# A change to a kernel

A Trainium2 kernel in raw Bass. Each change is traced through the code before it is run; then its result is given, and at the end why.

## The kernel

This version passes the check below. Parts that the changes do not touch are left out, as marked.

~~~python
from contextlib import ExitStack
import numpy as np
import concourse.bass as bass
from concourse import mybir
F32 = mybir.dt.float32
I32 = mybir.dt.int32
U32 = mybir.dt.uint32
BF16 = mybir.dt.bfloat16
ALU = mybir.AluOpType
ACT = mybir.ActivationFunctionType
AX = mybir.AxisListType.X
P = 128
D = 192
HI, LO = 128, 64
S = 256
CT = 4
# ... lines 17 to 29 left out
def wait(eng, sem, value):
    if isinstance(value, int) and value <= 0:
        return
    eng.wait_ge(sem, value)
def build(nc, tokens, embedding, pos_enc, w_uv_d, w_z_d, w_o_d, gain_d, vec_d, bout, w_qkv_d, b_qkv_d, w_out_d,
          b_out_d, w_ffn_d, b_ffn_d, rope_d, out):
    L = w_uv_d.shape[1]
    V = embedding.shape[0]
    NT = tokens.shape[0]
    NCH = NT // CT
    ITEMS = L * NCH
    FIRST = 4
    with ExitStack() as ctx:
        def sb(name, shape, dt=F32):
            return ctx.enter_context(nc.sbuf_tensor(name, shape, dt))
        def ps(name):
            return ctx.enter_context(nc.psum_tensor(name, [P, 512], F32))
        def sem(name):
            return ctx.enter_context(nc.semaphore(name))
        vec = sb("vec", [P, L, 2, NV])
        gain = sb("gain", [P, L, 3, 2])
        bo_row = sb("bo_row", [P, L, D])
        pos = sb("pos", [P, 2, D])
        ident = sb("ident", [P, P])
# ... lines 54 to 60 stand in the diff
        w_ffn_words = sb("w_ffn_words", [P, 2, D // 4], I32)
        w_ffn = sb("w_ffn", [P, 2, D], BF16)
# ... lines 63 to 65 left out
        identr = sb("identr", [P, P], F32R)
        tok_i = sb("tok_i", [NT, P], I32)
        tok_f = sb("tok_f", [NT, P])
        tok_n = sb("tok_n", [NT, P])
# ... lines 70 to 75 stand in the diff
        raw_uv = sa("raw_uv", [P, 3, UV_COLS])
        raw_z = sa("raw_z", [P, 2, Z_COLS])
        gain_rows = sa("gain_rows", [P, 2, P])
# ... lines 79 to 82 left out
        w_o = sa("w_o", [P, L, 2, D])
# ... lines 84 to 104 left out
        cb_l = sa("cb_l", [LO, 2, 2, S])
# ... lines 106 to 114 left out
        v_aug = sb("v_aug", [P, 2, 2, H, 2 * DH])
        probs = sb("probs", [P, 2, 2, 4 * S])
# ... lines 117 to 124 stand in the diff
        or_t = sb("or_t", [P, 2 * S])
        xn2 = sb("xn2", [P, 2, D])
# ... lines 127 to 131 left out
        rstd2 = sb("rstd2", [P, 4])
        y_out = sb("y_out", [P, 2, 2, D])
        (B_UH, B_VH, B_UVL, B_ZH, B_ZCL, B_BH, B_BL, B_CH) = [ps(f"bank{i}") for i in range(8)]
# ... lines 135 to 151 left out
        s_layer = [sem(f"s_layer{l}") for l in range(L)]
        gain_spread = sem("gain_spread")
        means_done = sem("means_done")
        w_centred = sem("w_centred")
# ... lines 156 to 161 stand in the diff
        ln_step = sem("ln_step")
        rstd_ready = sem("rstd_ready")
# ... lines 164 to 176 left out
        sv_ready = sem("sv_ready")
# ... lines 178 to 189 left out
        x_updated = sem("x_updated")
        s_out = [sem(f"s_out{k}") for k in range(2)]
# ... lines 192 to 202 stand in the diff
        def tile_of(c, k):
            return bass.ds((c * CT + k) * D, D)
        def steps(eng, step):
            LEAD = 6
            for l in range(L):
                for k in range(LEAD):
                    m = l * NCH + k
                    step(lambda lag, m=m: item(m - lag), l, k)
                last = NCH - (4 if l == 0 else 2)
                with eng.Fori(0, (last - LEAD) // 2) as j:
                    for s in range(2):
                        base = LEAD + s
                        step(lambda lag, l=l, base=base, j=j: (
                            l * NCH + base - lag + 2 * j, l, base - lag + 2 * j, (base - lag) % 2), l, None)
                for m in range(l * NCH + last, (l + 1) * NCH):
                    step(lambda lag, m=m: item(m - lag), l, m - l * NCH)
            for m in range(ITEMS, ITEMS + 4):
                step(lambda lag, m=m: item(m - lag), L, m - ITEMS)
        def item(n):
            return (n, n // NCH, n % NCH, n % 2) if 0 <= n < ITEMS else None
        def first_of_layer(it):
            return isinstance(it[0], int) and it[2] == 0
# ... lines 225 to 230 stand in the diff
        LEAD2 = 10
# ... lines 232 to 242 left out
        def rows_of(n, k):
# ... lines 244 to 251 stand in the diff
        @block.sync
        def _(sp):
            sp.dma_start(tok_i[:], tokens).then_inc(s_tok, 16)
            sp.dma_start(pos[:], pos_enc.rearrange("(h p) d -> p h d", p=P)).then_inc(s_pos, 16)
            sp.dma_start(gain[:], gain_d).then_inc(s_w, 16)
            sp.dma_start(vec[:], vec_d).then_inc(s_w, 16)
            def layer_loads(l):
                wait(sp, w_split, 4 * l)
                sp.dma_start(raw_uv[:], w_uv_d[:, l]).then_inc(s_layer[l], 16)
                sp.dma_start(raw_z[:], w_z_d[:, l]).then_inc(s_layer[l], 16)
            layer_loads(0)
            for n in range(2):
                sp.wait_ge(s_emb[n], 16 * CT)
            sp.dma_start(w_o[:], w_o_d).then_inc(s_wo, 16)
# ... lines 266 to 272 stand in the diff
            sp.dma_start(b_out[:], b_out_d.broadcast_to([P, D])).then_inc(s_w2, 16)
            sp.dma_start(b_ffn[:], b_ffn_d.broadcast_to([P, D])).then_inc(s_w2, 16)
# ... lines 275 to 280 stand in the diff
                    n, s = it
                    wait(sp, mt_saved, n + 1)
                    for j in range(2):
                        sp.dma_start(q_t[HS * j + AUG:HS * j + AUG + 1, s, :, :].bitcast(F32),
                                     mx_t[j * H // 2:(j + 1) * H // 2, s, :].bitcast(F32)).then_inc(mt_placed[s], 16)
                it = at(7)
                if it is not None:
                    n, s = it
                    wait(sp, y_ready, n + 1)
                    sp.dma_start(out.rearrange("b (k p) d -> b p k d", p=P)[n], y_out[:, s]).then_inc(s_out[s], 16)
            steps2(sp, step)
# ... lines 292 to 298 stand in the diff
            pool.wait_ge(s_ident, 1)
            nc.gpsimd.affine_select(out=ident[:], in_=ident[:], compare_op=ALU.not_equal, fill=1.0, base=0,
                                    pattern=[[-1, P]], channel_multiplier=1).then_inc(s_ident, 1)
            nc.gpsimd.memset(ones[:], 1.0).then_inc(s_ones, 1)
            def index(n, c, s):
                e = n if isinstance(n, int) and n < FIRST else s
                if not isinstance(n, int) or n >= FIRST:
                    wait(pool, x_loaded, n - 1)
                    wait(pool, s_idx4, n)
                nc.gpsimd.tensor_copy(idx4[:, e, :], idx[:, bass.ds(c * CT, CT)]).then_inc(s_idx4, 1)
            def gather(n, c, s):
                e = n if isinstance(n, int) and n < FIRST else s
                for k in range(CT):
                    nc.gpsimd.indirect_dma_start(
                        out=emb[:, e, k * D:(k + 1) * D], out_offset=None, in_=embedding,
                        in_offset=bass.IndirectOffsetOnAxis(ap=idx4[:, e, k:k + 1], axis=0)).then_inc(s_emb[e], 16)
# ... lines 315 to 317 left out
            for n in range(FIRST):
                wait(pool, s_idx4, n + 1)
                gather(n, n, n % 2)
                if n == 1:
# ... lines 322 to 324 left out
                    nc.gpsimd.memset(sv_l[LO:P], 0.0).then_inc(s_zero, 1)
                    pool.wait_ge(s_zero, 4)
                    nc.gpsimd.memset(hc_l[LO:P], 0.0).then_inc(s_zero, 1)
                    pool.wait_ge(s_zero, 5)
            LN = 6
            def inverse_deviation(it):
# ... lines 331 to 340 left out
                nc.gpsimd.tensor_tensor(a, y, y, ALU.mult).then_inc(ln_step, 1)
                wait(pool, ln_step, LN * n + 3)
                nc.gpsimd.tensor_tensor(a, a, ve, ALU.mult).then_inc(ln_step, 1)
                wait(pool, ln_step, LN * n + 4)
                nc.gpsimd.tensor_tensor(a, a, const[:, 1, :], ALU.mult).then_inc(ln_step, 1)
# ... lines 346 to 348 left out
                nc.gpsimd.tensor_tensor(rstd[:, s, :], y, a, ALU.mult).then_inc(rstd_ready, 1)
            def bias_rows(it):
# ... lines 351 to 353 left out
                if n == 0 if isinstance(n, int) else False:
                    pool.wait_ge(s_wo, 16 * (1 + L))
# ... lines 356 to 369 left out
            pool.wait_ge(s_w2, W2_ALL)
# ... lines 371 to 376 left out
            def add_rows(n, bias, sem_):
                r = x[:, bass.ds(n * 2 * D, 2 * D)].rearrange("p (k d) -> p k d", d=D)
                nc.gpsimd.tensor_tensor(r, r, bias[:][:, None, :].broadcast_to([P, 2, D]), ALU.add).then_inc(sem_, 1)
            def inverse_deviation2(m):
                if isinstance(m, int) and m >= SEQ + 6:
                    return
                ve, y, a = lnt2[:, 0, :], lnt2[:, 1, :], lnt2[:, 2, :]
                wait(pool, var2_ready, m + 2)
                wait(pool, xn1_ready, min(m, SEQ) if isinstance(m, int) else m)
                wait(pool, xn2_ready, m - 6)
                nc.gpsimd.tensor_tensor(ve, mv2[:, :, 1], const[:, 0, :], ALU.add).then_inc(ln2_step, 1)
                wait(pool, ln2_step, LN * m + 1)
                nc.gpsimd.tensor_tensor(y, ve, const[:, 1, :], ALU.pow).then_inc(ln2_step, 1)
                wait(pool, ln2_step, LN * m + 2)
                nc.gpsimd.tensor_tensor(a, y, y, ALU.mult).then_inc(ln2_step, 1)
                wait(pool, ln2_step, LN * m + 3)
                nc.gpsimd.tensor_tensor(a, a, ve, ALU.mult).then_inc(ln2_step, 1)
                wait(pool, ln2_step, LN * m + 4)
                nc.gpsimd.tensor_tensor(a, a, const[:, 1, :], ALU.mult).then_inc(ln2_step, 1)
                wait(pool, ln2_step, LN * m + 5)
# ... lines 397 to 403 stand in the diff
                    wait(pool, v_saved, n + 1)
                    wait(pool, av_done, 3 * (n - 1))
                    nc.gpsimd.tensor_tensor(
# ... lines 407 to 413 stand in the diff
                    for t in range(2):
                        wait(pool, qk_saved, 2 * n + t + 1)
                        wait(pool, roped, 4 * n + 2 * t)
                        w = qk_rows[:, s, t].rearrange("p (h i d) -> p h i d", i=2, d=DH // 2)[:, :, :, 0:R]
                        for i in range(2):
                            nc.gpsimd.tensor_tensor(rot[:, 0, :, i, :], w[:, :, 1 - i, :],
                                                    rope[:, 1, t, i, :][:, None, :].broadcast_to([P, 2 * H, R]), ALU.mult)
                        nc.gpsimd.tensor_tensor(rot[:, 1], w,
                                                rope[:, 0, t][:, None, :, :].broadcast_to([P, 2 * H, 2, R]),
                                                ALU.mult).then_inc(roped, 1)
                        wait(pool, roped, 4 * n + 2 * t + 1)
# ... lines 425 to 430 stand in the diff
                                qk_rows[:, s, t, o * D:(o + 1) * D].rearrange("p (h d) -> p h d", d=DH),
                                parts[:, s, t, o, :, 0:DH].bitcast(F32), ALU.subtract)
                        last.then_inc(parts_ready, 1)
# ... lines 434 to 440 stand in the diff
                    n, s = it
# ... lines 442 to 445 left out
        def _(pe):
            pe.wait_ge(s_ident, 2)
            pe.wait_ge(s_tokstep, 4)
            nc.tensor.transpose(B_ZH[:, 0:NT], tok_n[:], ident[0:NT, 0:NT]).then_inc(s_tokT, 1)
# ... lines 450 to 452 left out
            def means(l):
# ... lines 454 to 462 left out
                last.then_inc(means_done, 1)
            def uv_product(l, col, out):
                c, s = slice(col, col + HI), l % 2
                passes = ((w_uv[:, s, 0, c], ht[0]), (w_uv[:, s, 1, c], ht[1]), (w_uv[:, s, 2, c], ht[2]),
# ... lines 467 to 470 left out
            def z_product(l, col, b, out):
                c, s = slice(col, col + HI), l % 2
                passes = ((w_z[:, s, 0, c], ucr_h), (w_z[:, s, 1, c], ucr_l), (w_z[:, s, 0, c], ucr_r),
# ... lines 474 to 477 left out
            def uv(it, centred):
# ... lines 479 to 484 left out
                wait(pe, sv_ready, n)
# ... lines 486 to 489 left out
                uv_product(l, UV_V, B_VH).then_inc(uv_done, 1)
# ... lines 491 to 514 left out
            def rows(it):
# ... lines 516 to 518 left out
                if first_of_layer(it) and l == 0:
                    pe.wait_ge(s_wo, 16 * (1 + L))
                wait(pe, sv_ready, n + 1)
# ... lines 522 to 531 left out
                for k in range(CT):
                    tk = slice(k * P, (k + 1) * P)
# ... lines 534 to 537 left out
            def b_c(it):
                if it is None:
                    return
                n, l, c, s = it
                wait(pe, ht_ready, ahead(n, 3))
# ... lines 543 to 550 stand in the diff
                rows(at(4))
                b_c(at(3))
# ... lines 553 to 571 stand in the diff
                                     start=(k == 0), stop=False, skip_group_check=True)
                for k in range(2):
                    last = nc.tensor.matmul(dst[:, k * D:(k + 1) * D], turned[0:LO, S + k * P:S + (k + 1) * P],
                                            w[0:LO, 1, cols], start=False, stop=True, skip_group_check=True)
                return last
            def turn_heads(it, g):
# ... lines 578 to 580 left out
                wait(pe, parts_ready, 2 * (n + 1))
# ... lines 582 to 587 left out
            def scores(it, g):
# ... lines 589 to 591 left out
                wait(pe, tr_saved, 6 * n + g + 1)
# ... lines 593 to 627 left out
            def turn_max(it):
                if it is None:
                    return
                n, s = it
                wait(pe, max_done, 6 * (n + 1))
# ... lines 633 to 655 stand in the diff
                n, s = it
                wait(pe, ot_saved, n + 1)
                for g in range(3):
                    last = nc.tensor.transpose(B_OR[t][:, g * P:(g + 1) * P], o_t[:, g * S + t * P:g * S + (t + 1) * P],
                                               ident[:])
                last.then_inc(or_done, 1)
            def turn_o(it):
# ... lines 663 to 666 left out
                rows_turned(o_rows, B_OTT, ident[:]).then_inc(ott_done, 1)
            def project_o(it):
# ... lines 669 to 672 left out
                both_rows_times(or_t, w_out, slice(0, D), B_WO).then_inc(wo_done, 1)
            def turn_xq(it):
# ... lines 675 to 678 left out
                rows_turned(xq, B_XT.bitcast(BF16), identb[:]).then_inc(xt_done, 1)
            def feed_forward(it):
# ... lines 681 to 684 left out
                both_rows_times(xq_t, w_ffn, slice(0, D), B_FF).then_inc(ff_done, 1)
            def emptied(at, lag, sem_, count, add):
                it = at(lag)
                if it is not None:
                    wait(pe, sem_, count * it[0] + add)
            def step2(at):
                for g in range(6):
# ... lines 692 to 697 stand in the diff
                    scores_t(at(4), g)
                    scores(at(3) if g == 0 else at(2), (g - 1) % 6)
                    if g == 2:
                        emptied(at, 2, tr_saved, 6, 2)
                        turn_back(at(5), 0)
                    elif g == 3:
                        emptied(at, 2, tr_saved, 6, 3)
                        turn_back(at(5), 1)
                        emptied(at, 5, ot_saved, 1, 1)
                        turn_xq(at(7))
# ... lines 708 to 714 stand in the diff
                        emptied(at, 8, xt_saved, 1, 1)
                    if g % 2 == 0:
# ... lines 717 to 723 stand in the diff
                    elif g == 2:
                        emptied(at, 5, o_ready, 2, 1)
                        project_qk(at(1), 1)
                    elif g == 3:
                        emptied(at, 5, o_ready, 2, 2)
                        project_v(at(1))
                    elif g == 5:
                        emptied(at, 5, x1_ready, 1, 1)
# ... lines 732 to 734 left out
        def _(act):
            act.wait_ge(s_ident, 2)
            act.activation(identr[:], ident[:], ACT.Identity).then_inc(s_identr, 1)
# ... lines 738 to 740 left out
            def round_weights(l):
                s = l % 2
                wait(act, c_done, (l - 1) * NCH)
                act.wait_ge(s_layer[l], W_LAYER)
                for k in range(2):
                    act.activation(w_z[:, s, k, :], raw_z[:, k, :], ACT.Identity).then_inc(w_rounded, 1)
                act.wait_ge(w_centred, 3 * (l + 1))
                for k in range(3):
                    act.activation(w_uv[:, s, k, :], raw_uv[:, k, :], ACT.Identity).then_inc(w_rounded, 1)
            def v(l, part, which):
                return vec[:, l, part, which:which + 1]
            def save_u(it, part):
# ... lines 753 to 755 left out
                if part:
                    wait(act, ul_done, n + 1)
                    wait(act, taps, 6 * n)
                    act.activation(u_l[:, :, 3:3 + S], B_UVL[0:LO, :].rearrange("p (b t) -> p b t", b=2), ACT.Identity,
                                   bias=v(l, 1, V_BU)[0:LO]).then_inc(u_saved, 1)
# ... lines 761 to 765 left out
            def first_tap(it, part):
# ... lines 767 to 769 left out
                if part:
                    wait(act, uc_ready, n - 1)
                    wait(act, inp_step, 2 * (n - 1))
                    act.activation(uc_l[:, s], B_UVL[0:LO, :].rearrange("p (b t) -> p b t", b=2), ACT.Identity,
                                   scale=v(l, 1, V_W3)[0:LO], bias=v(l, 1, V_CB)[0:LO]).then_inc(tap_first_l, 1)
# ... lines 775 to 777 left out
            def decay(it):
# ... lines 779 to 789 left out
                act.activation(cb_l[:, s], B_ZCL[LO:P, :].rearrange("p (b t) -> p b t", b=2), ACT.Identity,
                               bias=v(l, 1, V_BC)[LO:P]).then_inc(decay_ready, 1)
# ... lines 792 to 820 left out
            def gates(it):
# ... lines 822 to 827 left out
                act.activation(sv_l[0:LO, s, :], B_UVL[LO:P, :], ACT.Sigmoid,
                               bias=v(l, 1, V_BV)[LO:P]).then_inc(sv_ready, 1)
            round_weights(0)
            def step(at, l, k):
# ... lines 832 to 838 left out
                round_uc(at(2))
# ... lines 840 to 845 stand in the diff
            act.activation(w_ffn[:, 0, :], w_ffn_words[:, 0, :].bitcast(I8), ACT.Identity)
            act.activation(w_ffn[0:LO, 1, :], w_ffn_words[0:LO, 1, :].bitcast(I8), ACT.Identity)
            act.activation(identb[:], ident[:], ACT.Identity).then_inc(s_const, 1)
            def turned(src, dst, t_sem, n, done):
# ... lines 850 to 855 stand in the diff
                n, s = it
# ... lines 857 to 862 left out
            def save_heads(it, g):
# ... lines 864 to 869 left out
                act.activation(k_t[:, s, g, :], B_HEADS[g][:, S:2 * S], ACT.Identity).then_inc(tr_saved, 1)
            def high_parts(it, t):
# ... lines 872 to 874 left out
                wait(act, roped, 4 * n + 2 * t + 2)
# ... lines 876 to 881 left out
                last.then_inc(hi_ready, 1)
            def save_max(it):
# ... lines 884 to 888 left out
                act.activation(mx_t[:, s, :], B_MT[0:H, 0:S], ACT.Identity, scale=-1.0).then_inc(mt_saved, 1)
            def save_o(it):
# ... lines 891 to 894 left out
                act.activation(o_t[:, 0:2 * S], B_OT[:], ACT.Identity)
                act.activation(o_t[:, 2 * S:3 * S], B_OT2[:, 0:S], ACT.Identity).then_inc(ot_saved, 1)
# ... lines 897 to 902 stand in the diff
                        turned(B_OTT, or_t, ott_done, at(5)[0], ott_saved)
                    save_heads(at(2), g)
# ... lines 905 to 911 stand in the diff
                        high_parts(at(1), 0)
# ... lines 913 to 916 left out
        def _(dve):
# ... lines 918 to 922 left out
            nc.vector.tensor_scalar(tok_n[:], tok_f[:], 0.0, float(V), ALU.is_lt, ALU.mult).then_inc(s_tokstep, 1)
# ... lines 924 to 931 left out
            nc.vector.tensor_scalar(vec[:, :, :, V_BD], vec[:, :, :, V_BD], -1.0, None, ALU.mult).then_inc(s_nbd, 1)
            def v(l, part, which):
                return vec[:, l, part, which:which + 1]
            def spread_gain(l):
                wait(dve, means_done, l)
                for k in range(2):
                    nc.vector.tensor_scalar(gain_rows[:, k, :], gain[:, l, k, 0:1].broadcast_to([P, P]), 1.0 / D, None,
                                            ALU.mult).then_inc(gain_spread, 1)
            def centre_weights(l):
                dve.wait_ge(means_done, l + 1)
                for k in range(3):
                    nc.vector.scalar_tensor_tensor(out=raw_uv[:, k, :], in0=raw_uv[:, k, :], scalar=gain[:, l, k, 0:1],
                                                   in1=B_VH[:, 0:UV_COLS], op0=ALU.mult,
                                                   op1=ALU.subtract).then_inc(w_centred, 1)
# ... lines 946 to 952 left out
                for part, rows in ((0, whole), (1, low)):
                    b = v(l, part, V_CB)[rows]
                    last = nc.vector.scalar_tensor_tensor(out=b, in0=v(l, part, V_BU)[rows], scalar=v(l, part, V_W3)[rows],
                                                          in1=b, op0=ALU.mult, op1=ALU.add)
                last.then_inc(w_biased, 1)
            def split_weights(l):
                s = l % 2
                dve.wait_ge(w_rounded, 5 * (l + 1))
                for k in range(2):
                    nc.vector.tensor_tensor(w_z_rest[:, s, k, :], raw_z[:, k, :], w_z[:, s, k, :].bitcast(F32),
                                            ALU.subtract).then_inc(w_split, 1)
# ... lines 964 to 969 stand in the diff
                wait(dve, s_emb[e], 16 * CT if isinstance(n, int) and n < FIRST else 8 * CT * (n - s))
                nc.vector.tensor_tensor(
                    x[:, bass.ds(c * CT * D, CT * D)].rearrange("p (b h d) -> p b (h d)", b=2, h=2),
                    emb[:, e, :].rearrange("p (b h d) -> p b (h d)", b=2, h=2),
                    pos[:].rearrange("p h d -> p (h d)")[:, None, :].broadcast_to([P, 2, 2 * D]),
                    ALU.add).then_inc(x_loaded, 1)
            def rows_there(it):
# ... lines 977 to 979 left out
                wait(dve, x_loaded, n + 1 if l == 0 else 0)
                wait(dve, x_updated, n - NCH + 1 if l > 0 else 0)
# ... lines 982 to 1012 left out
            def other_taps(it, ks):
# ... lines 1014 to 1016 left out
                for k in ks:
                    for part in (1, 0):
                        if k == 0:
                            wait(dve, tap_first_l if part else tap_first_h, n + 1)
                        else:
                            wait(dve, taps, 6 * n + 2 * (k - 1) + 2 - part)
# ... lines 1023 to 1025 left out
                        nc.vector.scalar_tensor_tensor(out=uc, in0=uk, scalar=w[0:LO] if part else w, in1=uc,
                                                       op0=ALU.mult, op1=ALU.add).then_inc(taps, 1)
            def rest_of_uc(it, part):
# ... lines 1029 to 1031 left out
                wait(dve, uc_rounded, 2 * n + 2 - part)
                if part == 0:
                    nc.vector.tensor_tensor(ucr_r[:, s, :], uc_h[:, s].rearrange("p b t -> p (b t)"),
                                            ucr_h[:, s, :].bitcast(F32), ALU.subtract).then_inc(uc_ready, 1)
# ... lines 1036 to 1038 left out
            def recurrence(it):
# ... lines 1040 to 1043 left out
                nc.vector.scalar_tensor_tensor(out=inp_h[:], in0=B_BH[:].rearrange("p (b t) -> p b t", b=2),
                                               scalar=v(l, 0, V_BB), in1=uc_h[:, s], op0=ALU.add,
                                               op1=ALU.mult).then_inc(inp_step, 1)
                nc.vector.scalar_tensor_tensor(out=inp_l[:], in0=B_BL[0:LO, :].rearrange("p (b t) -> p b t", b=2),
                                               scalar=v(l, 1, V_BB)[0:LO], in1=uc_l[:, s], op0=ALU.add,
                                               op1=ALU.mult).then_inc(inp_step, 1)
# ... lines 1050 to 1064 left out
                nc.vector.scalar_tensor_tensor(out=hc_h[:], in0=B_CH[:], scalar=v(l, 0, V_BC),
                                               in1=hs_h[:].rearrange("p b t -> p (b t)"), op0=ALU.add,
                                               op1=ALU.mult).then_inc(hc_step, 1)
                wait(dve, scan_step, 2 * n + 2)
                nc.vector.tensor_tensor(hc_l[0:LO, :], cb_l[:, s].rearrange("p b t -> p (b t)"),
                                        hs_l[:].rearrange("p b t -> p (b t)"), ALU.mult).then_inc(hc_step, 1)
# ... lines 1071 to 1076 left out
            def residual(it):
# ... lines 1078 to 1082 left out
                for k in (2, 3, 0, 1):
                    xt = x[:, tile_of(c, k)]
                    last = nc.vector.scalar_tensor_tensor(out=xt, in0=B_O[k // 2][:, (k % 2) * D:(k % 2 + 1) * D],
                                                          scalar=ysb[:, s, k:k + 1], in1=xt, op0=ALU.mult, op1=ALU.add)
# ... lines 1087 to 1095 left out
            centre_weights(0)
            split_weights(0)
# ... lines 1098 to 1103 stand in the diff
                recurrence(at(4))
                rows_there(at(-1))
# ... lines 1106 to 1112 left out
                rest_of_uc(at(2), 0)
                save_y(at(4))
# ... lines 1115 to 1120 stand in the diff
            dve.wait_ge(s_const, 7)
            dve.wait_ge(s_w2, W2_ALL)
            dve.wait_ge(x_updated, ITEMS)
            nc.vector.memset(mv2[:], 1.0).then_inc(var2_ready, 1)
            def norm_statistics(first, second):
                for it, k0 in ((first, 0), (second, 2)):
                    if it is not None:
                        for k in range(2):
                            last = nc.vector.bn_stats(st2[:, k0 + k, :], x[:, rows_of(it[0], k)])
                last.then_inc(stats2_done, 1)
            def norm_variances(first, second):
                for it, k0 in ((first, 0), (second, 2)):
# ... lines 1133 to 1135 left out
                last.then_inc(var2_ready, 1)
            def norm_rows(m, it, k0, dst, done):
                if it is None:
                    return
                n, s = it
                wait(dve, rstd2_ready, m + 1)
                for k in range(2):
# ... lines 1143 to 1148 stand in the diff
                n, s = it
                wait(dve, s_done, 6 * n + g + 1)
# ... lines 1151 to 1155 left out
            def save_qk(it, t):
# ... lines 1157 to 1159 left out
                wait(dve, qk_done, 2 * n + t + 1)
                wait(dve, parts_ready, 2 * (n - 1))
                nc.vector.tensor_tensor(qk_rows[:, s, t, :], B_QK[t][:, 0:2 * D], b_qkv[:, 0:2 * D], ALU.add
                                        ).then_inc(qk_saved, 1)
            def save_v(it):
# ... lines 1165 to 1167 left out
                wait(dve, v_done, n + 1)
                wait(dve, v_placed, n - 1)
                nc.vector.tensor_copy(v_rows[:, s].rearrange("p t d -> p (t d)"), B_V[:, 0:2 * D]).then_inc(v_saved, 1)
# ... lines 1171 to 1182 left out
            def add_attention(it):
# ... lines 1184 to 1189 left out
                nc.vector.tensor_tensor(r, B_WO[:, 0:2 * D], r, ALU.add).then_inc(x1_ready, 1)
            def quantise(it, k):
# ... lines 1192 to 1194 left out
                if k == 0:
                    wait(dve, xn2_ready, n + 1)
                    nc.vector.tensor_scalar(xn2[:], xn2[:], 50.0, ROUND, ALU.mult, ALU.add).then_inc(q_step, 1)
# ... lines 1198 to 1201 left out
                else:
                    wait(dve, q_step, 2 * n + 2)
                    wait(dve, xt_done, n)
                    nc.vector.tensor_scalar(xq[:], xn2[:], ROUND, None, ALU.subtract).then_inc(xq_ready, 1)
# ... lines 1206 to 1215 left out
            def step2(at):
                m, first, second = at(None), at(0), at(6)
                norm = first is not None or second is not None
                if second is not None:
                    wait(dve, x1_ready, second[0] + 1)
                if norm:
                    wait(dve, var2_ready, m + 1)
                maxima(at(3), 5)
                if norm:
                    norm_statistics(first, second)
                    wait(dve, stats2_done, m + 1)
                    wait(dve, rstd2_ready, m)
                    wait(dve, xn1_ready, min(m, SEQ) if isinstance(m, int) else m)
                    wait(dve, xn2_ready, m - 6)
                maxima(at(2), 0)
                if norm:
                    norm_variances(first, second)
                save_qk(at(1), 0)
                normalise(at(5), 0)
                maxima(at(2), 1)
# ... lines 1236 to 1244 stand in the diff
                norm_rows(m, second, 2, xn2, xn2_ready)
                maxima(at(2), 3)
                quantise(second, 0)
                quantise(second, 1)
                add_attention(at(5))
                maxima(at(2), 4)
                quantise(second, 2)
# ... lines 1252 to 1257 left out
    return np.stack([np.stack([cos, cos], axis=2), np.stack([-sin, sin], axis=2)], axis=1).astype(np.float32)
def kernel(**inputs):
# ... lines 1260 to 1264 left out
    tokens = _np.ascontiguousarray(g["x"].reshape(-1, P))
    def columns(m, order):
        mats = [m[k][:, :HI] if high else m[k][:, HI:] for k, high in order]
        return _np.concatenate(mats, axis=1).transpose(2, 0, 1)
# ... lines 1269 to 1271 left out
    uv = _np.stack([uv[:HI], _np.concatenate([uv[HI:], uv[:LO]], axis=0), uv[LO:]], axis=2)
    z = columns(mats, (("z", 1), ("z", 0), ("C", 0), ("B", 0), ("B", 1), ("C", 1)))
    z = _np.stack([z[:HI], _np.concatenate([z[HI:], z[HI:]], axis=0)], axis=2)
    wo = g["L0_tok_Wout"].transpose(2, 0, 1)
# ... lines 1276 to 1281 stand in the diff
                    axis=-1).transpose(1, 0, 2)
    vec = _np.stack([vec[:HI], _np.concatenate([vec[HI:], vec[HI:]], axis=0)], axis=2)
# ... lines 1284 to 1290 stand in the diff
        "b_ffn_dram": g["L0_ffn_bias"][None], "rope_dram": rope_table(),
    }
    arrays = {k: _np.ascontiguousarray(v) for k, v in arrays.items()}
# ... lines 1294 to 1299 left out
~~~

## The check

Each version is built for the chip and then run in the instruction-level simulator with its race detector on. The run must end, and the outputs must be finite and agree with the reference within bounds. A version can fail by a data race, a semaphore race, a deadlock, NaN or inf, wrong values, a read of memory that it has not written, or a refusal by the build. The simulator fills memory that was never written with NaN and refuses most reads of bytes that still belong to an earlier tile.

## Change 1, to the kernel above

~~~diff
--- before.py
+++ after.py
@@ -54,7 +54,8 @@
         ones = sb("ones", [P, 1])
         const = sb("const", [P, 3, CT])
         x = sb("x", [P, NT * D])
-        w_qkv = sb("w_qkv", [P, 2, 3 * D])
+        w_qkv = sb("w_qkv", [P, 3, 3 * D], F32R)
+        w_qkv_rest = sb("w_qkv_rest", [P, 2, 3 * D], F32R)
         b_qkv = sb("b_qkv", [P, 3 * D])
         w_out = sb("w_out", [P, 2, D])
         b_out = sb("b_out", [P, D])
@@ -70,6 +71,7 @@
         idx = sb("idx", [P, NT + CT], I32)
         idx4 = sb("idx4", [P, FIRST, CT], I32)
         emb = sb("emb", [P, FIRST, CT * D])
+        raw_qkv = emb[:, 0:3, 0:3 * D]
         layers_memory = ctx.enter_context(ExitStack())
         def sa(name, shape, dt=F32):
             return layers_memory.enter_context(nc.sbuf_tensor(name, shape, dt))
@@ -117,8 +119,8 @@
         mx = sb("mx", [P, 2, 2, H])
         mx_t = sb("mx_t", [H, 2, S], F32R)
         rot = sb("rot", [P, 2, 2 * H, 2, R])
-        xn1 = sb("xn1", [P, 2, 2, D])
-        h1_t = sb("h1_t", [P, 2 * S])
+        xs1 = sb("xs1", [P, 2, 2, 2 * D], F32R)
+        h1_t = sb("h1_t", [P, 2, 3, P], F32R)
         o_t = sb("o_t", [P, 3 * S])
         o_sum = sb("o_sum", [P, 2, H])
         o_rows = sb("o_rows", [P, 2, D])
@@ -156,6 +158,11 @@
         w_biased = sem("w_biased")
         w_rounded = sem("w_rounded")
         w_split = sem("w_split")
+        mean_spread = sem("mean_spread")
+        qkv_means = sem("qkv_means")
+        qkv_centred = sem("qkv_centred")
+        qkv_rounded = sem("qkv_rounded")
+        qkv_split = sem("qkv_split")
         x_loaded = sem("x_loaded")
         stats_done = sem("stats_done")
         var_ready = sem("var_ready")
@@ -192,11 +199,11 @@
         s_w2 = sem("s_w2")
         s_const = sem("s_const")
         mt_placed = [sem(f"mt_placed{k}") for k in range(2)]
-        names = """stats2_done var2_ready ln2_step rstd2_ready xn1_ready t1_done h1_ready qk_done qk_saved roped hi_ready parts_ready v_done v_saved
+        names = """stats2_done var2_ready ln2_step rstd2_ready xs1_rounded xn1_ready t1_done h1_ready qk_done qk_saved roped hi_ready parts_ready v_done v_saved
             v_placed tr_done tr_saved s_done max_done mt_done mt_saved st_done exp_done av_done
             ot_saved or_done o_step o_ready ott_done ott_saved wo_done x1_biased x1_ready xn2_ready
             q_step xq_ready xt_done xt_saved ff_done x2_biased y_ready""".split()
-        (stats2_done, var2_ready, ln2_step, rstd2_ready, xn1_ready, t1_done, h1_ready, qk_done, qk_saved, roped, hi_ready, parts_ready, v_done, v_saved,
+        (stats2_done, var2_ready, ln2_step, rstd2_ready, xs1_rounded, xn1_ready, t1_done, h1_ready, qk_done, qk_saved, roped, hi_ready, parts_ready, v_done, v_saved,
          v_placed, tr_done, tr_saved, s_done, max_done, mt_done, mt_saved, st_done, exp_done, av_done,
          ot_saved, or_done, o_step, o_ready, ott_done, ott_saved, wo_done, x1_biased, x1_ready, xn2_ready,
          q_step, xq_ready, xt_done, xt_saved, ff_done, x2_biased, y_ready) = [sem(name) for name in names]
@@ -225,6 +232,8 @@
         def ahead(n, k):
             return min(n + k, ITEMS) if isinstance(n, int) else n + k
         PREP_SPREAD, PREP_MEANS, PREP_CENTRE, PREP_ROUND, PREP_SPLIT = 2, 3, 4, 4, 5
+        QKV_SPREAD, QKV_MEANS, QKV_CENTRE, QKV_ROUND, QKV_SPLIT = 2, (3, 4), (4, 5), 14, 15
+        QKV_COLS = ((0, 2 * D), (2 * D, 3 * D))
         def prepared(l, k, place):
             return l + 1 if k == place and l + 1 < L else None
         SEQ = NT // 2
@@ -244,8 +253,8 @@
             return bass.ds((2 * n + k) * D, D)
         B_S, B_ST, B_OT, B_OT2 = (B_UH, B_VH), (B_UVL, B_ZH), B_BH, B_BL
         B_W = (B_ZCL, B_CH)
-        B_H1, B_MT, B_QK, B_OR, B_V, B_OTT, B_FF, B_WO = (
-            B_W[1], B_W[0], (B_W[0], B_W[1]), (B_W[1], B_W[0]), B_W[0], B_W[1], B_W[1], B_W[1])
+        B_H1, B_H2, B_MT, B_QK, B_OR, B_V, B_OTT, B_FF, B_WO = (
+            B_W[1], B_W[0], B_W[0], (B_W[0], B_W[1]), (B_W[1], B_W[0]), B_W[0], B_W[1], B_W[1], B_W[1])
         B_HEADS = [B_W[k] for k in (0, 1, 0, 1, 0, 0)]
         B_XT = B_OT2[:, S:2 * S]
         block = ctx.enter_context(nc.Block())
@@ -266,7 +275,6 @@
             for i in range(L):
                 sp.dma_start(bo_row[:, i, :], bout[i:i + 1, :].broadcast_to([P, D])).then_inc(s_wo, 16)
             for k, (lo, hi) in enumerate(((0, P), (P, D))):
-                sp.dma_start(w_qkv[0:hi - lo, k, :], w_qkv_d[lo:hi]).then_inc(s_w2, 16)
                 sp.dma_start(w_out[0:hi - lo, k, :], w_out_d[lo:hi]).then_inc(s_w2, 16)
                 sp.dma_start(w_ffn_words[0:hi - lo, k, :], w_ffn_d[lo:hi]).then_inc(s_w2, 16)
             sp.dma_start(b_qkv[:], b_qkv_d.broadcast_to([P, 3 * D])).then_inc(s_w2, 16)
@@ -275,6 +283,9 @@
             sp.dma_start(rope[:], rope_d).then_inc(s_w2, 16)
             for l in range(1, L):
                 layer_loads(l)
+                if l == 1:
+                    sp.wait_ge(x_loaded, NCH)
+                    sp.dma_start(raw_qkv, w_qkv_d).then_inc(s_w2, 16)
             def step(at):
                 it = at(3)
                 if it is not None:
@@ -292,7 +303,7 @@
             for s in range(2):
                 sp.wait_ge(s_out[s], 16 * SEQ // 2)
         W_LAYER = 16 * 2
-        W2_ALL = 16 * 10
+        W2_ALL = 16 * 9
         @block.gpsimd
         def _(pool):
             nc.gpsimd.memset(ident[:], 0.0).then_inc(s_ident, 1)
@@ -397,7 +408,20 @@
                 nc.gpsimd.tensor_tensor(a, a, const[:, 2, :], ALU.add).then_inc(ln2_step, 1)
                 wait(pool, ln2_step, LN * m + 6)
                 nc.gpsimd.tensor_tensor(rstd2[:], y, a, ALU.mult).then_inc(rstd2_ready, 1)
+            def rounded_there(m, it):
+                if it is not None:
+                    wait(pool, rstd2_ready, m + 1)
+                    wait(pool, t1_done, 2 * (it[0] - 1))
+            def round_rows2(it):
+                if it is None:
+                    return
+                n, s = it
+                nc.gpsimd.tensor_tensor(xs1[:, s, :, 0:D], x[:, bass.ds(n * 2 * D, 2 * D)].rearrange("p (k d) -> p k d", d=D),
+                                        rstd2[:, 0:2][:, :, None].broadcast_to([P, 2, D]), ALU.mult
+                                        ).then_inc(xs1_rounded, 1)
             def step2(at):
+                inverse_deviation2(at(None))
+                rounded_there(at(None), at(0))
                 it = at(3)
                 if it is not None:
                     n, s = it
@@ -407,7 +431,7 @@
                         v_aug[:, s, :, :, 0:DH], v_rows[:, s].rearrange("p k (h d) -> p k h d", d=DH),
                         b_qkv[:, 2 * D:3 * D].rearrange("p (h d) -> p h d", d=DH)[:, None].broadcast_to([P, 2, H, DH]),
                         ALU.add).then_inc(v_placed, 1)
-                inverse_deviation2(at(None))
+                round_rows2(at(0))
                 it = at(1)
                 if it is not None:
                     n, s = it
@@ -425,6 +449,8 @@
                         nc.gpsimd.tensor_tensor(w, rot[:, 0], rot[:, 1], ALU.add).then_inc(roped, 1)
                     for t in range(2):
                         wait(pool, hi_ready, 2 * n + t + 1)
+                        if t == 1 and at(0) is not None:
+                            wait(pool, xn1_ready, at(0)[0] + 1)
                         for o, at_ in ((0, DH), (1, 2 * DH)):
                             last = nc.gpsimd.tensor_tensor(
                                 parts[:, s, t, o, :, at_:at_ + DH],
@@ -434,7 +460,8 @@
                 it = at(0)
                 if it is not None:
                     n, s = it
-                    wait(pool, xn1_ready, n + 1)
+                    if at(1) is None:
+                        wait(pool, xn1_ready, n + 1)
                     add_rows(n, b_out, x1_biased)
                 it = at(6)
                 if it is not None:
@@ -543,8 +570,17 @@
                 z_product(l, B_H, s, B_BH)
                 z_product(l, B_L, s, B_BL).then_inc(b_done, 1)
                 z_product(l, C_H, s, B_CH).then_inc(c_done, 1)
+            def qkv_mean(part):
+                lo, hi = QKV_COLS[part]
+                pe.wait_ge(s_w2, W2_ALL)
+                pe.wait_ge(mean_spread, 1)
+                nc.tensor.matmul(B_VH[:, 0:hi - lo], gain_rows[:, 0, :], raw_qkv[:, 0, lo:hi], start=True, stop=False)
+                nc.tensor.matmul(B_VH[:, 0:hi - lo], gain_rows[0:LO, 1, :], raw_qkv[0:LO, 1, lo:hi], start=False,
+                                 stop=True).then_inc(qkv_means, 1)
             means(0)
             def step(at, l, k):
+                if l == L - 1 and k in QKV_CENTRE:
+                    pe.wait_ge(qkv_centred, 3 * (QKV_CENTRE.index(k) + 1))
                 uv(at(2), prepared(l, k, PREP_CENTRE))
                 z_c(at(3))
                 transposes(at(1))
@@ -553,19 +589,19 @@
                 if (to := prepared(l, k, PREP_MEANS)) is not None:
                     wait(pe, sv_ready, at(2)[0] + 1)
                     means(to)
+                if l == L - 1 and k in QKV_MEANS:
+                    wait(pe, sv_ready, at(2)[0] + 1)
+                    qkv_mean(QKV_MEANS.index(k))
             steps(pe, step)
             pe.wait_ge(s_w2, W2_ALL)
             pe.wait_ge(s_const, 6)
+            pe.wait_ge(qkv_split, 2)
             def rows_turned(src, dst, idn):
                 for k in range(2):
                     nc.tensor.transpose(dst[:, k * P:(k + 1) * P], src[:, k, 0:HI], idn)
                 for k in range(2):
                     last = nc.tensor.transpose(dst[0:LO, S + k * P:S + (k + 1) * P], src[:, k, HI:D], idn)
                 return last
-            def rows_times(turned, k, w, cols, dst):
-                nc.tensor.matmul(dst, turned[:, k * P:(k + 1) * P], w[:, 0, cols], start=True, stop=False)
-                return nc.tensor.matmul(dst, turned[0:LO, S + k * P:S + (k + 1) * P], w[0:LO, 1, cols],
-                                        start=False, stop=True)
             def both_rows_times(turned, w, cols, dst):
                 for k in range(2):
                     nc.tensor.matmul(dst[:, k * D:(k + 1) * D], turned[:, k * P:(k + 1) * P], w[:, 0, cols],
@@ -633,23 +669,35 @@
                 for t in range(2):
                     last = nc.tensor.transpose(B_MT[0:H, t * P:(t + 1) * P], mx[:, s, t, :], ident[:])
                 last.then_inc(mt_done, 1)
-            def turn_x1(it):
+            X1_PARTS = [(t_, g_) for t_ in range(2) for g_ in range(3)]
+            def turn_x1(it, second):
                 if it is None:
                     return
                 n, s = it
                 wait(pe, xn1_ready, n + 1)
-                rows_turned(xn1[:, s], B_H1, ident[:]).then_inc(t1_done, 1)
+                for k, (t_, g_) in enumerate(X1_PARTS[4:] if second else X1_PARTS[:4]):
+                    dst = B_H2[:, S + k * P:S + (k + 1) * P] if second else B_H1[:, k * P:(k + 1) * P]
+                    last = nc.tensor.transpose(dst.bitcast(F32R), xs1[:, s, t_, g_ * P:(g_ + 1) * P], identr[:])
+                last.then_inc(t1_done, 1)
+            def qkv_product(t_, cols, dst):
+                passes = ((0, w_qkv[:, 0, cols]), (1, w_qkv[:, 1, cols]), (2, w_qkv[:, 2, cols]),
+                          (0, w_qkv_rest[:, 0, cols]), (1, w_qkv_rest[:, 1, cols]))
+                for k, (g_, w) in enumerate(passes):
+                    last = nc.tensor.matmul(dst, h1_t[:, t_, g_, :], w, start=(k == 0), stop=(k == len(passes) - 1))
+                return last
             def project_qk(it, t):
                 if it is None:
                     return
                 n, s = it
-                wait(pe, h1_ready, n + 1)
-                rows_times(h1_t, t, w_qkv, slice(0, 2 * D), B_QK[t][:, 0:2 * D]).then_inc(qk_done, 1)
+                wait(pe, h1_ready, 2 * n + 2)
+                qkv_product(t, slice(0, 2 * D), B_QK[t][:, 0:2 * D]).then_inc(qk_done, 1)
             def project_v(it):
                 if it is None:
                     return
                 n, s = it
-                both_rows_times(h1_t, w_qkv, slice(2 * D, 3 * D), B_V).then_inc(v_done, 1)
+                for t in range(2):
+                    last = qkv_product(t, slice(2 * D, 3 * D), B_V[:, t * D:(t + 1) * D])
+                last.then_inc(v_done, 1)
             def turn_back(it, t):
                 if it is None:
                     return
@@ -692,6 +740,7 @@
                     if g == 1:
                         emptied(at, 2, tr_saved, 6, 1)
                         turn_max(at(3))
+                        turn_x1(at(1), True)
                     elif g == 5:
                         emptied(at, 5, ott_saved, 1, 1)
                         project_o(at(5))
@@ -708,7 +757,7 @@
                     elif g == 4:
                         emptied(at, 2, tr_saved, 6, 4)
                         turn_o(at(5))
-                    emptied(at, *((3, tr_saved, 6, 6), (1, h1_ready, 1, 1), (1, qk_saved, 2, 1), (1, qk_saved, 2, 2),
+                    emptied(at, *((3, tr_saved, 6, 6), (1, h1_ready, 2, 1), (1, qk_saved, 2, 1), (1, qk_saved, 2, 2),
                                   (1, v_saved, 1, 1), (2, tr_saved, 6, 5))[g])
                     turn_heads(at(2), g)
                     if g == 0:
@@ -717,7 +766,7 @@
                         values(at(5) if g == 0 else at(4), (g // 2 - 1) % 3)
                     if g == 0:
                         emptied(at, 8, y_ready, 1, 1)
-                        turn_x1(at(1))
+                        turn_x1(at(1), False)
                     elif g == 1:
                         emptied(at, 3, mt_saved, 1, 1)
                         project_qk(at(1), 0)
@@ -840,6 +889,10 @@
                 gates(at(2))
                 if (to := prepared(l, k, PREP_ROUND)) is not None:
                     round_weights(to)
+                if l == L - 1 and k == QKV_ROUND:
+                    act.wait_ge(qkv_centred, 6)
+                    for p in range(3):
+                        act.activation(w_qkv[:, p, :], raw_qkv[:, p, :], ACT.Identity).then_inc(qkv_rounded, 1)
             steps(act, step)
             act.wait_ge(s_const, 6)
             act.wait_ge(s_w2, W2_ALL)
@@ -850,6 +903,11 @@
                 wait(act, t_sem, n + 1)
                 act.activation(dst[:, 0:S], src[:, 0:S], ACT.Identity)
                 act.activation(dst[0:LO, S:2 * S], src[0:LO, S:2 * S], ACT.Identity).then_inc(done, 1)
+            def save_x1(n, second):
+                wait(act, t1_done, 2 * n + (2 if second else 1))
+                parts_ = h1_t[:].rearrange("p t g r -> p (t g r)")
+                act.activation(parts_[:, 4 * P:6 * P] if second else parts_[:, 0:4 * P],
+                               B_H2[:, S:2 * S] if second else B_H1[:], ACT.Identity).then_inc(h1_ready, 1)
             def exps(it, g):
                 if it is None:
                     return
@@ -897,6 +955,8 @@
             def step2(at):
                 for g in range(6):
                     if g == 1:
+                        if at(1) is not None:
+                            save_x1(at(1)[0], True)
                         save_max(at(3))
                     exps(at(4), g)
                     if g == 4 and at(5) is not None:
@@ -905,7 +965,7 @@
                     if g == 0:
                         save_o(at(5))
                         if at(1) is not None:
-                            turned(B_H1, h1_t, t1_done, at(1)[0], h1_ready)
+                            save_x1(at(1)[0], False)
                     elif g == 3:
                         if at(7) is not None:
                             turned(B_XT.bitcast(BF16), xq_t, xt_done, at(7)[0], xt_saved)
@@ -964,6 +1024,17 @@
                 for k in range(2):
                     nc.vector.tensor_tensor(w_uv_rest[:, s, k, :], raw_uv[:, k, :], w_uv[:, s, k, :].bitcast(F32),
                                             ALU.subtract).then_inc(w_split, 1)
+            def centre_qkv(part):
+                lo, hi = QKV_COLS[part]
+                dve.wait_ge(qkv_means, part + 1)
+                for p in range(3):
+                    nc.vector.tensor_tensor(raw_qkv[:, p, lo:hi], raw_qkv[:, p, lo:hi], B_VH[:, 0:hi - lo],
+                                            ALU.subtract).then_inc(qkv_centred, 1)
+            def split_qkv():
+                dve.wait_ge(qkv_rounded, 3)
+                for p in range(2):
+                    nc.vector.tensor_tensor(w_qkv_rest[:, p, :], raw_qkv[:, p, :], w_qkv[:, p, :].bitcast(F32),
+                                            ALU.subtract).then_inc(qkv_split, 1)
             def place(n, c, s):
                 wait(dve, x_loaded, n)
                 e = n if isinstance(n, int) and n < FIRST else s
@@ -1098,6 +1169,8 @@
             def step(at, l, k):
                 if (to := prepared(l, k, PREP_CENTRE)) is not None:
                     centre_weights(to)
+                if l == L - 1 and k in QKV_CENTRE:
+                    centre_qkv(QKV_CENTRE.index(k))
                 it = at(-2)
                 if it is not None and it[1] == 0:
                     place(it[0], it[2], it[3])
@@ -1115,6 +1188,11 @@
                 residual(at(4))
                 if (to := prepared(l, k, PREP_SPREAD)) is not None:
                     spread_gain(to)
+                if l == L - 1 and k == QKV_SPREAD:
+                    dve.wait_ge(means_done, L)
+                    nc.vector.memset(gain_rows[:], 1.0 / D).then_inc(mean_spread, 1)
+                if l == L - 1 and k == QKV_SPLIT:
+                    split_qkv()
                 if (to := prepared(l, k, PREP_SPLIT)) is not None:
                     split_weights(to)
             steps(dve, step)
@@ -1143,6 +1221,16 @@
                     last = nc.vector.tensor_scalar(dst[:, k, :], x[:, rows_of(n, k)], mv2[:, k0 + k, 0:1],
                                                    rstd2[:, k0 + k:k0 + k + 1], ALU.subtract, ALU.mult)
                 last.then_inc(done, 1)
+            def rest_of_rows2(m, it):
+                if it is None:
+                    return
+                n, s = it
+                wait(dve, xs1_rounded, n + 1)
+                for k in range(2):
+                    last = nc.vector.scalar_tensor_tensor(out=xs1[:, s, k, D:2 * D], in0=x[:, rows_of(n, k)],
+                                                          scalar=rstd2[:, k:k + 1], in1=xs1[:, s, k, 0:D].bitcast(F32),
+                                                          op0=ALU.mult, op1=ALU.subtract)
+                last.then_inc(xn1_ready, 1)
             def maxima(it, g):
                 if it is None:
                     return
@@ -1236,9 +1324,7 @@
                 save_qk(at(1), 1)
                 normalise(at(5), 1)
                 maxima(at(2), 2)
-                if first is not None:
-                    wait(dve, t1_done, first[0] - 1)
-                norm_rows(m, first, 0, xn1[:, at(0)[1]] if first is not None else None, xn1_ready)
+                rest_of_rows2(m, first)
                 save_v(at(1))
                 if second is not None:
                     wait(dve, xq_ready, second[0])
@@ -1276,6 +1362,8 @@
     wo = _np.stack([wo[:HI], _np.concatenate([wo[HI:], wo[HI:]], axis=0)], axis=2)
     ln = _np.stack([g["L0_tok_ln_g"], g["L0_tok_ln_b"]], axis=-1).transpose(1, 0, 2)
     ln = _np.stack([ln[:HI], _np.concatenate([ln[HI:], ln[:LO]], axis=0), ln[LO:]], axis=2)
+    qkv = _np.concatenate([g["L0_attn_wq"], g["L0_attn_wk"], g["L0_attn_wv"]], axis=0).T
+    qkv = _np.stack([qkv[:HI], _np.concatenate([qkv[HI:], qkv[:LO]], axis=0), qkv[LO:]], axis=1)
     b_in, cw = g["L0_tok_b_in"], g["L0_tok_convw"]
     vec = _np.stack([g["L0_tok_ln_g"], g["L0_tok_ln_b"], b_in[:, :D], b_in[:, D:], cw[:, :, 0], cw[:, :, 1],
                      cw[:, :, 2], cw[:, :, 3], g["L0_tok_convb"], g["L0_tok_bd"], g["L0_tok_bB"], g["L0_tok_bC"]],
@@ -1284,7 +1372,7 @@
     arrays = {
         "tokens_dram": tokens, "embedding_dram": g["L0_tok_embedding"], "pos_dram": g["L0_tok_pos_enc"],
         "w_uv_dram": uv, "w_z_dram": z, "w_o_dram": wo, "gain_dram": ln, "vec_dram": vec, "bout_dram": g["L0_tok_bout"],
-        "w_qkv_dram": _np.concatenate([g["L0_attn_wq"], g["L0_attn_wk"], g["L0_attn_wv"]], axis=0).T,
+        "w_qkv_dram": qkv,
         "b_qkv_dram": _np.concatenate([g["L0_attn_bq"], g["L0_attn_bk"], g["L0_attn_bv"]])[None],
         "w_out_dram": g["L0_attn_wo"].T, "b_out_dram": g["L0_attn_bo"][None],
         "w_ffn_dram": g["L0_ffn_weight_t"].view(_np.int32),
~~~

### Trace

1. The diff, in order.
 - `w_qkv` becomes `[P,3,576]` F32R; `w_qkv_rest` `[P,2,576]` is new.
 - `raw_qkv` is a view of `emb`, slots 0 to 2, 576 of 768 columns.
 - `xn1` becomes `xs1` `[P,2,2,384]`; `h1_t` becomes `[P,2,3,P]`.
 - Six semaphores are added, as are the QKV places 2, (3,4), (4,5), 14, 15, and bank name `B_H2 = B_W[0]`.
 - SP: two `w_qkv` loads go, one late load comes, `W2_ALL` is 9*16.
 - Pool: `inverse_deviation2` moves to the front; `rounded_there` and `round_rows2` are new; the `xn1_ready` wait moves.
 - PE: `qkv_mean`, the split `turn_x1`, five-pass `qkv_product`.
 - ACT: rounding, `save_x1`. DVE: centre, split, spread, `rest_of_rows2`.
 - Host: `qkv` is stacked in three parts.

2. Algebra. Host parts are rows 0–127; 128–191 with 0–63; 64–191. An `xs1` row is hi(192) then rest(192), so groups are hi 0–127; hi 128–191 with rest 0–63; rest 64–191. Passes 0, 1, 2 give hi·W + rest·W. The two `w_qkv_rest` passes add the rounding remainder of W for hi, with a tiny extra product. The column mean uses part 0 whole and part 1 `[0:LO]`: 128+64 = 192 rows times 1/D. Centring W replaces subtraction of the row mean, since Σ(x−μ)W = Σx(W−mean). Values agree.

3. `s_w2` count: w_out 2, w_ffn 2, b_qkv, b_out, b_ffn, rope 4, raw_qkv 1 makes 9. That matches `16 * 9`, and every waiter asks for the total.

4. Can the raw load hit `emb` while gathers use it? SP does `sp.wait_ge(x_loaded, NCH)`; each `place` waits for its slot's gather and increments `x_loaded` after reading. All NCH chunks are thus gathered and read. The gather loop's end is among the left-out lines; the printed waits order every placed chunk. SP blocks here only after `layer_loads(1)`, and layer 0 needs nothing later from SP, so no cycle arises.

5. Do k = 14 and 15 occur as integers? For l>0, `last = NCH - 2`. The chosen numbers fit NCH = 16: `last` is 14, the dynamic part covers 6 to 13 in four trips, and 14, 15 are static. The size of `tokens` is not printed, so NCH = 16 rests on a reading of these constants and stays an assumption.

6. Token-phase order, last layer. DVE at k=2 waits `means_done >= L`, so all earlier reads of `gain_rows` are over; its memset increments `mean_spread`. PE ends k=3 with `sv_ready >= at(2)+1`, then writes `B_VH[:,0:384]`. DVE starts k=4 with `qkv_means >= 1`; PE starts k=4 with `qkv_centred >= 3` before `uv` rewrites B_VH. PE ends k=4 with columns 384–575; DVE at k=5 subtracts, PE waits for 6. DVE k=5 needs only PE k=4, whose demands repeat those of k=3. No loop of waits.

7. ACT at 14 waits `qkv_centred >= 6`; DVE at 15 waits `qkv_rounded >= 3`; PE enters phase two after `qkv_split >= 2`. The split waits for the rounds, so both weight tensors are covered. `B_VH` is the only PSUM input of the subtraction, which is legal on VectorE.

8. `xs1` reuse. Item n overwrites slot n%2, last read for item n-2. `rounded_there` waits `t1_done >= 2*(n-1)`: with two increments per item, items 0 to n-2 are fully turned. For n=0 and 1 the value is ≤0 and is skipped; n=5 needs 8. Later transposes finish in program order on TensorE per the Trainium skill's TensorE page, so the count means what it says.

9. DVE lost `wait(dve, t1_done, first[0] - 1)` and, for this tile, the `rstd2_ready` wait. Its replacement `wait(dve, xs1_rounded, n + 1)` is incremented by a Pool instruction issued after both waits, so each edge is carried. Pool's own read of `rstd2` waits `rstd2_ready, m + 1`. The next overwrite of `rstd2` waits `xn1_ready`, after both of these readers, and `xn2_ready`, after `norm_rows`.

10. `add_rows(n, b_out, …)` rewrites x in place. Is `xn1_ready` still waited? With `at(1)` present, the t==1 branch waits `at(0)[0] + 1`; with none, the `at(1) is None` branch does. Either way it precedes the add.

11. Phase-two deadlock, step m. Pool: deviation (DVE variances of m), `t1_done` from PE step m-1, `v_aug` needing `av_done` 3(m-4), met by `values(at(5), 2)` at PE g=0 of step m. Then `round_rows2`, then rope. DVE before `rest_of_rows2` needs `save_qk` and `maxima(at(2),2)`; those need PE to g=3, which needs heads whose parts Pool finished in step m-1. PE never needs Pool's rope of step m before then. Pool's parts t=1 wait for DVE's rest, which needs `round_rows2`, earlier on Pool. This closes without a cycle.

12. Bank B_W[0] at g=1: `turn_max` fills columns 0–255, then `turn_x1(True)` writes 256–511. Could ACT read B_MT during that write, a collision? ACT at g=1 runs `save_x1(..., True)` first, waiting `t1_done` 2n+2, so `save_max` begins after both writes. The head in that bank is cleared by `emptied(at, 2, tr_saved, 6, 1)`. `project_qk(…,0)` reuses the bank after `mt_saved` and `h1_ready` 2n+2, so both halves are empty.

13. Bank B_W[1]: `turn_x1(False)` writes 4*128 = 512 columns after `y_ready`; `turn_heads(at(2),1)` comes after `h1_ready` 2n+1. At m=1 there are no heads yet, and `xn1_ready` places PE after the layers. In `h1_t`, flattened parts 0–3 come from B_H1, 4–5 from B_H2 at `[S:2S]`, matching `X1_PARTS`.

14. `h1_t` overwritten by item n+1: ACT waits that item's `t1_done`, issued on PE after item n's `project_v`. Ordered by matmul completion order.

15. `project_v` opens two groups in one bank, both with start. The first ends before the second clears the bits; the Trainium skill's PSUM page says the clear leaves data in place. Nothing adds to the first half afterwards, so it survives.

16. Legality: Pool touches only SBUF; transposes have F32R in, identity and out alike; 384 columns fit a bank. Space: +2304, +4608, +3072, +1024 = 11008 bytes per partition at most; the total cannot be formed from the printed lines.

17. No fault is found in the printed lines. The riskiest access is the B_H2 write beside B_MT, closed by ACT's `save_x1` before `save_max`. Remaining doubt lies in unseen SBUF totals and NCH. The forecast is a pass.

Verdict before the run: it passes the check (chance of passing: 80 in 100).

### Result

The version passed the check. It also gave the right result on a Trainium2 chip.

## Why change 1 passed

A near version failed with a data race:

~~~text
PsumBankConflict: PSUM bank conflict (core 0): Activation READ(bank4) and the earlier PE WRITE(bank4) both use PSUM bank 4, partitions 0-31, and nothing orders them: the earlier instruction is PE instruction #4501 and engine Activation is only synchronized with PE instructions through #4499.
Prior Instruction I-5936 :  PE Matmult out=[dt.float32r@bank4_set+384:[[512, 128], [1, 128]]] in=[dt.float32r@identr_set:[[128, 128], [1, 128]], dt.float32r@xs1_set+640:[[1536, 128], [1, 128]]] start_tensor_calc=True stop_tensor_calc=True is_transpose=True tile_size=(128, 128) tile_position=(0, 0)  update:S[t1_done]++1
[cut]
~~~

From that version to this one (the hunks that bear on the fault; 4 others are left out):

~~~diff
--- before.py
+++ after.py
@@ -950,7 +956,7 @@
                 for g in range(6):
                     if g == 1:
-                        save_max(at(3))
                         if at(1) is not None:
                             save_x1(at(1)[0], True)
+                        save_max(at(3))
                     exps(at(4), g)
                     if g == 4 and at(5) is not None:
~~~

The place where the near version broke is bank 4, `B_W[0]`, which is both `B_MT` and `B_H2`. At g == 1 PE runs `turn_max(at(3))` into columns 0–255, then `turn_x1(at(1), True)` into columns 256–511. The passing ACT order, `save_x1(at(1)[0], True)` before `save_max(at(3))`, keeps them apart: `save_x1` waits `t1_done` at `2 * n + 2`, so both second-half transposes have completed before ACT reads the bank.

The near version called `save_max` first. Its message names the PE transpose #4501, at `bank4_set+384` (S + P), reading `xs1_set+640` (384 + 256: t 1, group 2), with `update:S[t1_done]`. That is the last transpose of `turn_x1(…, True)`. ACT was synchronised only through #4499, likely the last `turn_max` transpose. The reader, `Activation READ(bank4)`, is `save_max`: it reads `B_MT[0:H, 0:S]` and is the call that the diff moves, while `save_x1(…, True)` itself waits for the `t1_done` increment of #4501. The wait lines of `save_max` are left out.

The rule comes from the message and the Trainium skill's PSUM page: two engines may not touch one bank and quadrant at once, and disjoint columns do not help. On a chip that page gives PSUM_COLLISION and wrong reads; the near version on a chip: not run.

The trace in hindsight. The forecast was right. Step 12 decided it: it asked "Could ACT read B_MT during that write, a collision?" and closed it with ACT's `save_x1` running first, the very order the near version lacked.

Recounted: 9 loads for `W2_ALL`; `t1_done` 8 at n = 5; `av_done` 3(m-4) met at g = 0; 11008 bytes per partition added.

Step 5 rested on an assumption, NCH = 16, and step 16 on an SBUF total that the printed lines do not give. Step 4 left the end of the gather loop to omitted lines. The pass settles the space doubt for the build, and the right result fits places 14 and 15 being reached.

To carry over. When a change puts a second PE output into spare columns of a PSUM bank that another engine evacuates, check that the first read of that bank by that engine comes after a wait covering the last PE write there, not only the write of the columns it reads, or that PE waits for that read before its second write.
